# A change to a kernel

A Trainium2 kernel in raw Bass. Each change is traced through the code before it is run; then its result is given, and at the end why.

## The inputs

The reference program's inputs, by name, type and shape:

~~~text
x: float32 [2, 1024, 256]
cond_1024: float32 [2, 256]
L0_attn_Wq: float32 [256, 256]
L0_attn_Wk: float32 [256, 256]
L0_attn_Wv: float32 [256, 256]
L0_attn_conv_q: float32 [256, 4]
L0_attn_conv_k: float32 [256, 4]
L0_attn_conv_v: float32 [256, 4]
L0_attn_Wb: float32 [256, 4]
L0_attn_fir_s: float32 [256, 3]
L0_attn_fir_m: float32 [256, 15]
L0_attn_fir_l: float32 [256, 64]
L0_attn_gW1: float32 [5376, 512]
L0_attn_gb1: float32 [512]
L0_attn_gW2: float32 [512, 20]
L0_attn_gb2: float32 [20]
L0_attn_log_tau: float32 [4]
L0_attn_eps_logit: float32 [4, 5]
L0_attn_norm_w: float32 [64]
L0_attn_Wo: float32 [256, 256]
L0_cond2_W: float32 [256, 512]
L0_cond2_b: float32 [256]
L0_cond2_alpha: float32 [256]
L0_ffn_gate_w: float32 [8, 256]
L0_ffn_gate_b: float32 [8]
L0_ffn_w1: float32 [8, 1024, 256]
L0_ffn_b1: float32 [8, 1024]
L0_ffn_w2: float32 [8, 256, 1024]
L0_ffn_b2: float32 [8, 256]
~~~

## The kernel

This version passes the check below. Parts that the changes do not touch are left out, as marked.

~~~python
from collections import namedtuple
from contextlib import ExitStack
import numpy as np
import concourse.bass as bass
from concourse import mybir
F32 = mybir.dt.float32
ALU = mybir.AluOpType
ACT = mybir.ActivationFunctionType
AX = mybir.AxisListType
P = 128
B, T, D = 2, 1024, 256
C = D // P
J = C * B
H, DV = 4, 64
NP = 5
NS = 4
SUB = 4
DT = 0.001
PER_DT = float(np.float32(1) / np.float32(DT))
KQ = 4
FIR = (3, 15, 64)
FPAD = max(FIR)
CH = 64
CHUNKS = T // CH
HF = 512
E, EH = 8, 1024
N = 512
SEG = 128
BLOCKS = B * T // P + E - 1
BAND_M = CH - FIR[1] + 1
EARLY = 3
# ... lines 32 to 34 left out
def load_and_spike(nc, d, m):
# ... lines 36 to 38 left out
    UNITS = PARTS * J
    RING = J
    HALF = float(1.5 * 2 ** 23)
    I16 = mybir.dt.int16
    with ExitStack() as own:
        sb = lambda n, s, t=F32: own.enter_context(nc.sbuf_tensor("spike_" + n, s, t))
        sem = lambda n: m.early.enter_context(nc.semaphore("spike_" + n))
# ... lines 46 to 63 left out
        pick = sb("pick", [P, 2 * P])
# ... lines 65 to 76 left out
        w_in = [sem(f"gate_w_in{i}") for i in range(2)]
# ... lines 78 to 102 left out
        def _(act):
# ... lines 104 to 116 left out
            def first_count(u):
# ... lines 118 to 121 left out
                nc.scalar.activation(count[i][:, 2:].rearrange("p (t s) -> p s t", s=SUB), line[u % 2][:], ACT.Relu,
                                     bias=mid[:]).then_inc(rounded, 1)
# ... lines 124 to 159 left out
        def _(pe):
            pe.wait_ge(x_in, 5 * 16)
            for ch in range(CHUNKS):
                pe.wait_ge(w_in[ch % 2], 16 * (ch // 2 + 1))
                for i in range(W_CHUNK):
                    pair, a = divmod(ch * W_CHUNK + i, NS // 2)
                    at = P - 64 * a - pair
# ... lines 167 to 172 left out
        def _(dve):
# ... lines 174 to 238 left out
            with dve.If(wrong > 0):
                nc.vector.tensor_copy(v, v0[:]).then_inc(exact, 1)
                with dve.Fori(0, T) as t:
                    for k in range(SUB):
                        at = t * (6 * SUB + 1) + (6 * k + 1)
                        dve.wait_ge(exact, at)
                        nc.vector.scalar_tensor_tensor(u, m.xT[:, :, bass.ds(t, 1)].rearrange("p j o -> p (j o)"),
                                                       0.0, v, ALU.max, ALU.bypass).then_inc(exact, 1)
                        dve.wait_ge(exact, at + 1)
                        nc.vector.scalar_tensor_tensor(u, u, DT, v, ALU.mult, ALU.add).then_inc(exact, 1)
                        dve.wait_ge(exact, at + 2)
                        nc.vector.tensor_scalar(n, u, HALF, HALF, ALU.add, ALU.subtract).then_inc(exact, 1)
                        dve.wait_ge(exact, at + 3)
                        nc.vector.tensor_tensor(more, n, u, ALU.is_gt).then_inc(exact, 1)
                        dve.wait_ge(exact, at + 4)
                        nc.vector.tensor_tensor(s, n, more, ALU.subtract).then_inc(exact, 1)
                        dve.wait_ge(exact, at + 5)
                        nc.vector.tensor_tensor(v, u, s, ALU.subtract).then_inc(exact, 1)
                    nc.vector.tensor_scalar(m.hs[:, :, bass.ds(t, 1)].rearrange("p j o -> p (j o)"), s, PER_DT, None,
                                            ALU.mult).then_inc(exact, 1)
            dve.wait_ge(joined, 4)
def project(nc, d, m):
    with ExitStack() as own:
        sb = lambda n, s: own.enter_context(nc.sbuf_tensor("proj_" + n, s, F32))
        sem = lambda n: m.middle.enter_context(nc.semaphore("proj_" + n))
        w = sb("wqkv", [P, 3, C, D])
        wc = sb("wconv", [P, 3, C, KQ])
        wb4 = sb("wb4", [P, C, H])
# ... lines 267 to 316 stand in the diff
                for n in range(HALVES):
                    for k in range(C):
                        last = nc.tensor.matmul(pj[u % 2][:, n * N:(n + 1) * N], w[:, i, k, c * P:(c + 1) * P],
# ... lines 320 to 338 stand in the diff
            nc.gpsimd.memset(m.v[:, :, 0:FPAD], 0.0).then_inc(padded, 1)
            pool.wait_ge(padded, 2)
        @block.scalar
        def _(act):
            def silu(u):
                i, j = UNITS[u]
                act.wait_ge(conv_ready, u + 1)
# ... lines 346 to 399 stand in the diff
    G = 4
    PER = N // P
    STEP = PER * G
    STEPS = D // STEP
    RING = 3
    S_TAPS = FIR[0]
    with ExitStack() as own:
        sb = lambda n, s: own.enter_context(nc.sbuf_tensor("fir_" + n, s, F32))
        sem = lambda n: m.middle.enter_context(nc.semaphore("fir_" + n))
        vt = sb("vt", [P, WINDOWS, D])
        band = [sb(f"band{i}", [P, 2, STEP, CH]) for i in range(RING - 1)]
# ... lines 411 to 413 left out
        v_bank, y_bank, z_bank, s_bank = (
            [own.enter_context(nc.psum_tensor(f"fir_{n}_bank{i}", [P, N], F32)) for i in range(2)] for n in "vyzs")
        (taps_in, cleared, v_psum, vt_ready, short_step, short_ready, y_psum, y_ready, z_psum, z_ready, s_psum,
         s_ready, v_path) = map(sem, (
             "taps_in", "cleared", "v_psum", "vt_ready", "short_step", "short_ready", "y_psum", "y_ready", "z_psum",
             "z_ready", "s_psum", "s_ready", "v_path"))
        band_in = [sem(f"band_in{i}") for i in range(RING)]
# ... lines 421 to 425 left out
        LONG_AT = (2, 1)
        block = own.enter_context(nc.Block())
        @block.sync
        def _(sp):
            sp.dma_start(taps[:], d.fir_s.rearrange("(c p) n -> p c n", p=P)).then_inc(taps_in, 16)
            for s in range(STEPS):
# ... lines 432 to 436 left out
                now = slice(s * STEP, (s + 1) * STEP)
# ... lines 438 to 451 left out
        def _(pe):
            for i in range(V_BANKS):
                if i >= 2:
                    pe.wait_ge(vt_ready, i - 1)
                for w in range(2 * i, 2 * i + 2):
                    b, t0 = w // CHUNKS, w % CHUNKS * CH
                    for c in range(C):
                        at = w % 2 * D + c * P
# ... lines 460 to 473 left out
            def turned(n):
# ... lines 475 to 481 left out
            def short_turned(i):
# ... lines 483 to 485 left out
                for a in range(2 * i, 2 * i + 2):
                    b, t0 = divmod(a * P, T)
                    for c in range(C):
                        at = a % 2 * D + c * P
# ... lines 490 to 499 left out
        def _(act):
# ... lines 501 to 508 left out
            for n in range(STEPS):
# ... lines 510 to 512 left out
                nc.scalar.copy(y[n % 2], y_bank[n % 2][:]).then_inc(y_ready, 1)
# ... lines 514 to 517 left out
        def _(dve):
            dve.wait_ge(taps_in, 16)
            for j in range(J):
                out = short[:, j, :]
                nc.vector.tensor_scalar(out, m.v[:, j, FPAD - S_TAPS + 1:FPAD - S_TAPS + 1 + T], taps[:, j // B, 0:1], None,
                                        ALU.mult).then_inc(short_step, 1)
            for k in range(1, S_TAPS):
                off = FPAD - S_TAPS + 1 + k
                for j in range(J):
                    out = short[:, j, :]
                    dve.wait_ge(short_step, (k - 1) * J + j + 1)
                    nc.vector.scalar_tensor_tensor(out, m.v[:, j, off:off + T], taps[:, j // B, k:k + 1], out, ALU.mult,
                                                   ALU.add).then_inc(short_step if k < S_TAPS - 1 else short_ready, 1)
            dve.wait_ge(short_ready, J)
            for n in range(STEPS):
                dve.wait_ge(z_psum, n + 1)
                for f in range(2):
                    for half in range(2):
                        to = m.path[half * CH:(half + 1) * CH, :, LONG_AT[f], n * STEP:(n + 1) * STEP]
                        z = z_bank[n % 2][f * CH:(f + 1) * CH].rearrange("p (r q i h) -> p i r q h", r=PER, q=G, h=2)
                        nc.vector.tensor_copy(to.rearrange("p i (r q) -> p i r q", q=G),
                                              z[:, :, :, :, half]).then_inc(z_ready, 1)
            dve.wait_ge(z_ready, 4 * STEPS)
def attend(nc, d, m):
    g = m.mix
    PH = NP * H
# ... lines 544 to 556 stand in the diff
        tmp = sb("mix_tmp", [P, 4, PH])
# ... lines 558 to 566 stand in the diff
        bank = lambda n: own.enter_context(nc.psum_tensor("delta_" + n, [P, N], F32))
        wide = lambda x: x[:, 0:J * CH].rearrange("p (j t) -> p j t", j=J)
# ... lines 569 to 583 stand in the diff
                                max(n - FROM + 1, 0) * EARLY_TILES // (CHUNKS - FROM))
        block = own.enter_context(nc.Block())
        @block.sync
        def _(sp):
            sp.dma_start(upto[:], d.c_upto).then_inc(upto_in, 16)
            sp.dma_start(raw_in[:, 0, 0:H], d.log_tau.partition_broadcast(P)).then_inc(g.small_in, 16)
            sp.dma_start(raw_in[:, 1, :], d.eps_logit.rearrange("h p -> (h p)").partition_broadcast(P)).then_inc(g.small_in, 16)
            sp.wait_ge(g.w1s_scaled, 1)
            sp.dma_start(m.w1s[31:32, :], d.gb1.unsqueeze(0)).then_inc(g.b1_in, 16)
            sp.wait_ge(inv_scaled, 2)
            sp.dma_start(g.w1h[:], d.gW1[0:D, :].rearrange("(c p) n -> p c n", p=P)).then_inc(g.w1h_in, 16)
            sp.wait_ge(g.b1_in, 16)
            sp.wait_ge(g.w1h_in, 16)
        @block.gpsimd
        def _(pool):
            for e in range(2):
                nc.gpsimd.memset(tt[blk(e, 1), :, 0:BLK], 0.0).then_inc(cleared, 1)
            pool.wait_ge(cleared, 2)
            nc.gpsimd.memset(g.st[:], 0.0).then_inc(g.st_set, 1)
# ... lines 603 to 656 stand in the diff
                for j in range(J):
                    for e in range(2):
                        last = nc.tensor.matmul(out[hd(e), j, :], lhs(e, j), rhs(e, j), start=(start and j == 0),
                                                stop=True, skip_group_check=True)
                if done is not None:
                    last.then_inc(done, 1)
            def turned_k(n):
                if n:
                    pe.wait_ge(kt_ready, n)
                by_pair(k_bank, lambda e, j: m.k[hd(e), j, now(n)], lambda e, j: m.eye[hd(e), hd(e)], True, k_psum)
# ... lines 667 to 670 left out
            def rest_v(n):
                i, half = divmod(n, 2)
                for e in range(2):
                    v = m.path[hd(half), :, NP - 1, :].rearrange("p (b i) (c e v) -> p i e c b v", b=B, c=C, e=2)[:, i, e]
                    last = nc.tensor.matmul(r_bank[hd(e)].rearrange("p (c b) v -> p c b v", b=B), m.eye[hd(half), hd(half)], v,
                                            start=True, stop=True, skip_group_check=True)
                if n == 0:
                    last.then_inc(r_psum, 1)
            def rest_k(n):
                pe.wait_ge(state_ready, n)
                by_pair(r_bank, lambda e, j: m.k[hd(e), j, now(n)], lambda e, j: state[n % 2][hd(e), j, :], False, r_psum)
# ... lines 682 to 688 stand in the diff
                    pe.wait_ge(o_ready, 2 * n)
                    by_pair(o_bank, lambda e, j: m.q[hd(e), j, now(n)], lambda e, j: state[n % 2][hd(e), j, :], True, None)
            def new_state(n):
                pe.wait_ge(us_ready, n + 1)
                pe.wait_ge(kt_ready, n + 1)
                by_pair(s_bank, lambda e, j: kt[n % 2][hd(e), j, :], lambda e, j: us[n % 2][hd(e), j, :], n == 0, s_psum)
            def output_local(n):
                pe.wait_ge(loc_ready, n + 1)
                by_pair(o_bank, lambda e, j: loc[n % 2][hd(e), j, :], lambda e, j: us[n % 2][hd(e), j, :], n == 0, o_psum)
            raws(0)
            raws(1)
            pe.wait_ge(upto_in, 16)
            turned_k(0)
            local(0)
            pe.wait_ge(cleared, 2)
# ... lines 704 to 706 left out
            for n in range(CHUNKS):
# ... lines 708 to 718 left out
                else:
                    pe.wait_ge(us_ready, n + 1)
                output_local(n)
                if n == HALF - 3:
                    mids(1)
                if n == HALF - 2:
                    lows(1)
        @block.scalar
# ... lines 727 to 739 stand in the diff
                for g in range(MIDS):
                    act.wait_ge(mid_psum, h * MIDS + g + 1)
                    for e in range(2):
                        nc.scalar.mul(mid[blk(e, 1), g * CJ // MIDS:(g + 1) * CJ // MIDS, :].rearrange("p x c -> p (x c)"),
                                      p_bank[g][blk(e, 1), :], -1.0).then_inc(mid_ready, 1)
            def low_out(h):
                for g in range(MIDS):
                    act.wait_ge(low_psum, h * MIDS + g + 1)
                    for e in range(2):
# ... lines 749 to 768 stand in the diff
            raw_out(0)
            raw_out(1)
            act.wait_ge(g.small, 2)
            nc.scalar.activation(tmp[:, 1, 0:H], tmp[:, 0, 0:H], ACT.Exp, scale=-1.0).then_inc(g.soft_exp, 1)
            act.wait_ge(g.soft_exp, 1)
            nc.scalar.activation(tmp[:, 2, 0:H], tmp[:, 1, 0:H], ACT.Ln, bias=m.ones[:, 0:1]).then_inc(g.soft_exp, 1)
            nc.scalar.activation(tmp[:, 3, :], raw_in[:, 1, :], ACT.Sigmoid).then_inc(g.soft_exp, 1)
# ... lines 776 to 782 stand in the diff
                nc.scalar.copy(rest[n % 2][:], r_bank).then_inc(rest_ready, 1)
                if n + 1 < CHUNKS:
                    kt_out(n + 1)
                act.wait_ge(u_psum, n + 1)
                nc.scalar.copy(us[n % 2][:], u_bank).then_inc(us_ready, 1)
                if n < CHUNKS - 1:
                    act.wait_ge(s_psum, n + 1)
                    nc.scalar.copy(state[(n + 1) % 2][:], s_bank).then_inc(state_ready, 1)
                act.wait_ge(o_psum, n + 1)
                for e in range(2):
                    to = m.path[hd(half), :, NP - 2, :].rearrange("p (b i) (c e v) -> p i e c b v", b=B, c=C, e=2)[:, i, e]
                    nc.scalar.mul(to, o_bank[hd(e)].rearrange("p (c b) v -> p c b v", b=B), -1.0).then_inc(o_ready, 1)
                for a in early(n):
                    square(a)
                if n == HALF - 3:
# ... lines 798 to 823 stand in the diff
                dve.wait_ge(set_, 2 * h + 2)
            def grow(h, q):
                left, w = BLK - 1 - q, q + 1
                more = grown[:, 0:left * w].rearrange("p (i c) -> p i c", c=w)
                if q:
                    dve.wait_ge(inv_ready, h * (BLK - 1) + q)
                nc.vector.tensor_tensor(more, below[:, q + 1:, q].unsqueeze(2).broadcast_to([P, left, w]),
                                        inv[:, q, 0:w].unsqueeze(1).broadcast_to([P, left, w]), ALU.mult).then_inc(grown_ready, 1)
                dve.wait_ge(grown_ready, h * (BLK - 1) + q + 1)
                nc.vector.tensor_tensor(inv[:, q + 1:, 0:w], inv[:, q + 1:, 0:w], more, ALU.subtract).then_inc(inv_ready, 1)
            def send(h):
                dve.wait_ge(inv_ready, (h + 1) * (BLK - 1))
                nc.vector.tensor_tensor(inv[:], inv[:], beta[:].unsqueeze(1).broadcast_to([P, BLK, BLK]),
                                        ALU.mult).then_inc(inv_scaled, 1)
# ... lines 838 to 848 stand in the diff
                                        ALU.mult).then_inc(loc_ready, 1)
            def sums(a):
                at = lambda x: g.st[:, a, x:x + EARLY * H]
                by_head = lambda x: x.rearrange("q n (h v) -> q (n h) v", v=DV)
                nc.vector.tensor_reduce(at(0), by_head(m.path[:, a, 0:EARLY]), AX.X, ALU.add)
                nc.vector.tensor_reduce(at(64), by_head(m.path[:, a, 0:EARLY]), AX.X, ALU.add, apply_absolute_value=True)
                dve.wait_ge(g.sq_ready, a + 1)
                nc.vector.tensor_reduce(at(32), by_head(sq[:, a % 2]), AX.X, ALU.add).then_inc(g.sums, 1)
            def temperature():
                tau = raw_in[:, 0, 0:H]
                dve.wait_ge(g.small_in, 32)
                nc.vector.tensor_scalar(tmp[:, 1, 0:H], tau, -1.0, None, ALU.mult).then_inc(g.small, 1)
                dve.wait_ge(g.small, 1)
                nc.vector.tensor_tensor(tmp[:, 0, 0:H], tmp[:, 1, 0:H], tau, ALU.max).then_inc(g.small, 1)
            def mix_constants():
# ... lines 864 to 866 left out
                nc.vector.scalar_tensor_tensor(tau, tau, 0.0, tmp[:, 2, 0:H], ALU.max, ALU.add).then_inc(g.small, 1)
                nc.vector.tensor_scalar(g.eps[:], tmp[:, 3, :], 0.2, None, ALU.mult).then_inc(g.small, 1)
                dve.wait_ge(g.small, 4)
                nc.vector.tensor_scalar(tau, tau, 0.5, None, ALU.add).then_inc(g.small, 1)
                nc.vector.tensor_reduce(tmp[:, 1, 0:H], of(g.eps[:]), AX.X, ALU.add).then_inc(g.small, 1)
                dve.wait_ge(g.small, 6)
                nc.vector.reciprocal(tmp[:, 0, 0:H], tau).then_inc(g.small, 1)
                nc.vector.tensor_scalar(tmp[:, 2, 0:H], tmp[:, 1, 0:H], -1.0, 1.0, ALU.mult, ALU.add).then_inc(g.small, 1)
                dve.wait_ge(g.small, 8)
                nc.vector.tensor_copy(of(g.itau[:]), tmp[:, 0, 0:H].unsqueeze(2).broadcast_to([P, H, NP])).then_inc(g.small, 1)
                nc.vector.tensor_copy(of(g.keep[:]), tmp[:, 2, 0:H].unsqueeze(2).broadcast_to([P, H, NP])).then_inc(g.small, 1)
                nc.vector.tensor_scalar(m.w1s[0:96, :], m.w1s[0:96, :], 1.0 / DV, None, ALU.mult).then_inc(g.w1s_scaled, 1)
# ... lines 879 to 888 left out
            for n in range(1, CHUNKS):
                if n <= 4:
                    for q in range((n - 1) * SLICE, min(n * SLICE, BLK - 1)):
                        grow(1, q)
                if n == 4:
                    send(1)
                local(n)
                if n == FROM:
                    mix_constants()
                    dve.wait_ge(g.st_set, 2)
# ... lines 899 to 905 stand in the diff
    PH = NP * H
    sb = lambda n, s: life.enter_context(nc.sbuf_tensor("mix_" + n, s, F32))
    sem = lambda n: m.whole.enter_context(nc.semaphore("mix_" + n))
    g.st = sb("st", [P, B * T // P, P])
    g.w1h = sb("w1h", [P, C, HF])
    g.itau = sb("itau", [P, PH])
    g.eps = sb("eps", [P, PH])
    g.keep = sb("keep", [P, PH])
    g.small_in, g.w1h_in, g.w1s_scaled, g.b1_in, g.st_set, g.small, g.soft_exp, g.sq_ready, g.sums = map(sem, (
        "small_in", "w1h_in", "w1s_scaled", "b1_in", "st_set", "small", "soft_exp", "early_sq", "early_sums"))
    m.mix = g
def mix(nc, d, m):
    TILES = N // P
    CHUNKS = B * T // N
    PH = NP * H
    g = m.mix
    with ExitStack() as own:
        sb = lambda n, s: own.enter_context(nc.sbuf_tensor("mix_" + n, s, F32))
        sem = lambda n: m.whole.enter_context(nc.semaphore("mix_" + n))
        sq = sb("path_sq", [P, 2, NP, D])
# ... lines 926 to 932 left out
        top = sb("top", [P, TILES * H])
# ... lines 934 to 975 left out
        def _(act):
            def square(a):
                if a >= 2:
                    act.wait_ge(s.sq_sums, a - 1)
                now = late(a)
# ... lines 981 to 990 left out
            def norm(n):
                act.wait_ge(s.sq_sums, TILES * (n + 1))
                st = g.st[:, n * TILES:(n + 1) * TILES]
                nc.scalar.activation(st[:, :, 96:96 + PH], st[:, :, 32:32 + PH], ACT.Sqrt,
                                     bias=m.tiny[:]).then_inc(s.norm_ready, 1)
# ... lines 996 to 1081 left out
        def _(dve):
            def sums(a):
                now = late(a)
                at = lambda x: g.st[:, a, x:x + PH].rearrange("q (p h) -> q p h", h=H)[:, now.start:]
                x = path(a)[:, now.start:].rearrange("q p (h v) -> q p h v", v=DV)
                nc.vector.tensor_reduce(at(0), x, AX.X, ALU.add)
                nc.vector.tensor_reduce(at(64), x, AX.X, ALU.add, apply_absolute_value=True)
                dve.wait_ge(s.sq_ready, a + 1)
                nc.vector.tensor_reduce(at(32), sq[:, a % 2, now.start:].rearrange("q p (h v) -> q p h v", v=DV), AX.X,
                                        ALU.add).then_inc(s.sq_sums, 1)
# ... lines 1092 to 1169 left out
def recur(nc, d, m):
    SWEEPS, TOL = 7, 1.6e-5
    HALVES = T // N
    UNITS = B * HALVES * C
    ALL = SWEEPS * UNITS
    with ExitStack() as own:
        sb = lambda n, s: own.enter_context(nc.sbuf_tensor("recur_" + n, s, F32))
        sem = lambda n: m.whole.enter_context(nc.semaphore("recur_" + n))
        wg = sb("wg", [P, 2 * C, D])
        bias = sb("bias_g", [P, C])
# ... lines 1180 to 1200 left out
        RING = 4
# ... lines 1202 to 1211 left out
        def at(u):
# ... lines 1213 to 1278 left out
        def _(act):
            act.wait_ge(s.w_in, W_IN)
            for u in range(UNITS):
                b, t0, c = unit(u)
                j = c * B + b
                nc.scalar.activation(state[0][:, j, 1 + t0:1 + t0 + N], m.xT[:, j, t0:t0 + N], ACT.Tanh,
                                     scale=0.5).then_inc(s.h_ready, 1)
            for u in range(UNITS):
                b, t0, c = unit(u)
                act.wait_ge(s.zw_psum, u + 1)
                nc.scalar.activation(zw[:, c * B + b, t0:t0 + N], bank[u][:], ACT.Identity,
                                     bias=bias[:, c:c + 1]).then_inc(s.zw_ready, 1)
# ... lines 1291 to 1298 left out
            def slope(u):
# ... lines 1300 to 1306 left out
                nc.scalar.activation(out, out, ACT.Identity, bias=leak[:, c:c + 1],
                                     scale=leak_neg[:, c:c + 1]).then_inc(s.j_ready, 1)
# ... lines 1309 to 1406 left out
def experts(nc, d, m, out):
    TOK = B * T
    TILES = TOK // P
    K2 = EH // P
    with ExitStack() as own:
        sb = lambda n, s: own.enter_context(nc.sbuf_tensor("moe_" + n, s, F32))
        sem = lambda n: m.whole.enter_context(nc.semaphore("moe_" + n))
# ... lines 1414 to 1420 left out
        before = sb("before", [P, P])
# ... lines 1422 to 1427 left out
        top = sb("x_top", [P, TILES])
# ... lines 1429 to 1442 left out
        upto = sb("upto", [P, BLOCKS, E])
        eid = sb("eid", [P, BLOCKS])
        eid_i = own.enter_context(nc.sbuf_tensor("eid_i", [1, BLOCKS], I32))
        RING = 4
        row = sb("row", [P, RING, D])
# ... lines 1448 to 1468 left out
        def tokens(x, a, c):
            b, t0 = divmod(a * P, T)
            off = x.shape[2] - T
# ... lines 1472 to 1519 left out
        def _(pe):
# ... lines 1521 to 1572 left out
            def turn_hidden(g):
                for n in range(2):
                    pe.wait_ge(s.hid_ready, g * 2 + (n + 1))
                    for k in range(K2 // 2):
                        kk = n * (K2 // 2) + k
# ... lines 1578 to 1716 left out
                if g:
                    y_out(g - 1)
            y_out(BLOCKS - 1)
def constants():
    eye = np.eye(P, dtype=np.float32)
    i = np.arange(P)
    row, col = i[:, None], i[None, :]
    upto = -(row[:, 0:1] % CH <= col[0:1, 0:CH]).astype(np.float32)
# ... lines 1725 to 1735 stand in the diff
            "c_starts": np.tile(P * np.arange(BLOCKS + 1, dtype=np.float32), (P, 1)),
            "c_line": np.tile(np.arange(P, dtype=np.float32), (P, 1)),
            "c_tokens": (P * np.arange(B * T // P, dtype=np.float32)[None, :] + np.arange(P)[:, None]).astype(np.float32),
            "c_order": np.tile(np.arange(E, 0, -1, dtype=np.float32), (P, 1))}
def bands(taps):
    k = taps.shape[1]
    at = np.arange(P)[:, None] - CH - np.arange(CH)[None, :] + k - 1
    inside = (at >= 0) & (at < k)
    return np.where(inside, taps[:, np.clip(at, 0, k - 1)], np.float32(0)).transpose(1, 0, 2)
def layer_kernel(nc, ins, out):
    d = namedtuple("Inputs", ins)(**ins)
    with ExitStack() as ctx:
        def sb(name, shape, life=ctx):
            return life.enter_context(nc.sbuf_tensor(name, shape, F32))
# ... lines 1750 to 1753 left out
        m.eye = sb("eye", [P, P])
        m.ones = sb("ones", [P, P])
        m.eps6 = sb("eps6", [P, 1])
# ... lines 1757 to 1762 left out
            m.hs = sb("hs", [P, J, T], attn)
# ... lines 1764 to 1781 left out
                m.beta = sb("beta", [P, CHUNKS, J], delta)
# ... lines 1783 to 1826 left out
~~~

## The check

Each version is built for the chip and then run in the instruction-level simulator with its race detector on. The run must end, and the outputs must be finite and agree with the reference within bounds. A version can fail by a data race, a semaphore race, a deadlock, NaN or inf, wrong values, a read of memory that it has not written, or a refusal by the build. The simulator fills memory that was never written with NaN and refuses most reads of bytes that still belong to an earlier tile. The race detector takes semaphore waits and drains, with what follows from them, as order. Queue order serves between TensorE's matmuls and transposes, except in the row-tile case below; on another engine it does not order a compute instruction's write after an earlier compute instruction's read, whatever the distance. It also counts as data races, when nothing orders them, two engines on one PSUM bank and 32-partition quadrant, reads included; two matmuls from different row tiles of one tiling mode into one bank and quadrant; and two Pool instructions in which different Q7 cores both read or both write the same 16 partitions, the cores being counted from each operand's start partition. A wait on an engine's compute instruction covers its earlier compute instructions. Most reads of SBUF or PSUM bytes last written under another tensor's name are refused, padding included.

## Change 1, to the kernel above

~~~diff
--- before.py
+++ after.py
@@ -267,50 +267,65 @@
         pre = sb("pre", [P, 2, KQ - 1 + T])
         y = sb("y", [P, 2, T])
         sq = sb("sq", [P, 2, T])
-        pick = sb("pick", [P, 2 * P])
-        ROWS = 48
-        GROUPS = 2 * J * (T // N)
-        spread = m.mix.st[0:ROWS]
-        nrm = sb("nrm", [ROWS, N])
-        rn = sb("rn", [ROWS, N])
+        HALVES = T // N
+        GROUPS = J * HALVES
+        heads = sb("heads", [P, 2, 32])
+        spread = m.mix.st[:].rearrange("p a n -> p (a n)")[:, 0:GROUPS * P].rearrange("p (g n) -> p g n", n=P)
+        nrm = sb("nrm", [P, N])
+        rn = [sb(f"rn{i}", [P, N]) for i in range(2)]
         pj = [own.enter_context(nc.psum_tensor(f"pj{i}", [P, T], F32)) for i in range(2)]
-        ps = own.enter_context(nc.psum_tensor("ps", [P, N], F32))
+        ps = [own.enter_context(nc.psum_tensor(f"ps{i}", [P, N], F32)) for i in range(2)]
         pb = [own.enter_context(nc.psum_tensor(f"pb{i}", [P, N], F32)) for i in range(2)]
-        (w_in, padded, proj_ready, pre_ready, conv_step, conv_ready, silu_ready, sq_ready,
+        (w_in, small_in, spread_in, padded, proj_ready, pre_ready, tap_ready, conv_step, conv_ready, silu_ready, sq_ready,
          sum_ready, root_ready, rn_ready, spread_psum, unit_ready, beta_psum, beta_ready) = map(sem, (
-             "w_in", "padded", "proj_ready", "pre_ready", "conv_step", "conv_ready", "silu_ready",
-             "sq_ready", "sum_ready", "root_ready", "rn_ready", "spread_psum", "unit_ready", "beta_psum",
+             "w_in", "small_in", "spread_in", "padded", "proj_ready", "pre_ready", "tap", "conv_step", "conv_ready",
+             "silu_ready", "sq_ready", "sum_ready", "root_ready", "rn_ready", "spread_psum", "unit_ready", "beta_psum",
              "beta_ready"))
-        m.done_in_project = [w_in, padded, proj_ready, pre_ready, conv_step, conv_ready, silu_ready, sq_ready, sum_ready,
-                             root_ready, rn_ready, spread_psum, unit_ready, beta_psum, beta_ready]
-        UNITS = [(i, j) for i in range(3) for j in range(J)]
-        HALVES = T // N
+        m.done_in_project = [w_in, small_in, spread_in, padded, proj_ready, pre_ready, tap_ready, conv_step, conv_ready,
+                             silu_ready, sq_ready, sum_ready, root_ready, rn_ready, spread_psum, unit_ready, beta_psum,
+                             beta_ready]
+        UNITS = [(i, j) for i in (1, 0, 2) for j in range(J)]
+        LENGTHS = (m.k, m.q)
         NORMED = 2 * J
-        LAG = 2
         TILES = T // P
+        ROOT_AT = (6, 9)
+        SPREAD_AT = {7: (0, 4), 8: (4, 8), 10: (8, 12), 11: (12, 16)}
+        BETA_AT = {u: range((u - 1) * B * TILES // 6, u * B * TILES // 6) for u in range(1, 7)}
         dst = [lambda j: m.q[:, j, :], lambda j: m.k[:, j, :], lambda j: m.v[:, j, FPAD:]]
         block = own.enter_context(nc.Block())
         @block.sync
         def _(sp):
             for x in m.done_with:
                 sp.sem_clear(x)
-            for i, (a, cw) in enumerate(((d.Wq, d.conv_q), (d.Wk, d.conv_k), (d.Wv, d.conv_v))):
-                sp.dma_start(w[:, i], a.rearrange("(c p) n -> p c n", p=P)).then_inc(w_in, 16)
-                sp.dma_start(wc[:, i], cw.rearrange("(c p) n -> p c n", p=P)).then_inc(w_in, 16)
-            sp.dma_start(wb4[:], d.Wb.rearrange("(c p) n -> p c n", p=P)).then_inc(w_in, 16)
-            sp.dma_start(pick[:], d.c_pick).then_inc(w_in, 16)
-            sp.dma_start(spread, d.c_spread).then_inc(w_in, 16)
+            sp.dma_start(w[:, 1], d.Wk.rearrange("(c p) n -> p c n", p=P)).then_inc(w_in, 16)
+            for i, cw in enumerate((d.conv_q, d.conv_k, d.conv_v)):
+                sp.dma_start(wc[:, i], cw.rearrange("(c p) n -> p c n", p=P)).then_inc(small_in, 16)
+            sp.dma_start(wb4[:], d.Wb.rearrange("(c p) n -> p c n", p=P)).then_inc(small_in, 16)
+            sp.dma_start(heads[:], d.c_heads).then_inc(small_in, 16)
+            sp.dma_start(w[:, 0], d.Wq.rearrange("(c p) n -> p c n", p=P)).then_inc(w_in, 16)
+            sp.dma_start(w[:, 2], d.Wv.rearrange("(c p) n -> p c n", p=P)).then_inc(w_in, 16)
+            sp.dma_start(spread, d.c_spread).then_inc(spread_in, 16)
         @block.tensor
         def _(pe):
-            pe.wait_ge(w_in, 9 * 16)
             def sums(u):
-                pe.wait_ge(sq_ready, u + 1)
-                for n in range(HALVES):
-                    g = u * HALVES + n
-                    last = nc.tensor.matmul(ps[0:ROWS, :], pick[:, P - g:P - g + ROWS], sq[:, u % 2, n * N:(n + 1) * N],
-                                            start=(g == 0), stop=(g == GROUPS - 1))
+                i = u // J
+                pe.wait_ge(sq_ready, u + 2)
+                for x in (u, u + 1):
+                    for n in range(HALVES):
+                        at = (x % 2 * HALVES + n) * 32
+                        last = nc.tensor.matmul(ps[i][at:at + 32, :], heads[:, u % J // 2, :], sq[:, x % 2, n * N:(n + 1) * N],
+                                                start=(u % J == 0), stop=True, skip_group_check=True)
                 last.then_inc(sum_ready, 1)
+            def betas(tiles):
+                for a in tiles:
+                    b, i = divmod(a, TILES)
+                    for k in range(C):
+                        last = nc.tensor.matmul(pb[0][:, a * H:(a + 1) * H], m.hs[:, k * B + b, i * P:(i + 1) * P],
+                                                wb4[:, k, :], start=(k == 0), stop=(k == C - 1))
+                last.then_inc(beta_psum, 1)
             for u, (i, j) in enumerate(UNITS):
+                if u % J == 0:
+                    pe.wait_ge(w_in, 16 if u == 0 else 48)
                 if u >= 2:
                     pe.wait_ge(pre_ready, u - 1)
                 c, b = divmod(j, B)
@@ -320,19 +335,23 @@
                                                 m.hs[:, k * B + b, n * N:(n + 1) * N],
                                                 start=(k == 0), stop=(k == C - 1))
                 last.then_inc(proj_ready, 1)
-                if LAG <= u < LAG + NORMED:
-                    sums(u - LAG)
-            pe.wait_ge(rn_ready, 1)
-            for g in range(GROUPS):
-                if g >= 2:
-                    pe.wait_ge(unit_ready, g - 1)
-                nc.tensor.matmul(pb[g % 2][:], spread[:, g, :], rn[:], start=True, stop=True).then_inc(spread_psum, 1)
-            for a in range(B * TILES):
-                b, i = divmod(a, TILES)
-                for k in range(C):
-                    last = nc.tensor.matmul(ps[:, a * H:(a + 1) * H], m.hs[:, k * B + b, i * P:(i + 1) * P], wb4[:, k, :],
-                                            start=(k == 0), stop=(k == C - 1))
-            last.then_inc(beta_psum, 1)
+                if u in BETA_AT:
+                    if u == 1:
+                        pe.wait_ge(small_in, 5 * 16)
+                    betas(BETA_AT[u])
+                if u in (3, 5, 7, 9):
+                    sums(u - 3)
+                if u in SPREAD_AT:
+                    for g in range(*SPREAD_AT[u]):
+                        which = g // GROUPS
+                        if g == 0:
+                            pe.wait_ge(spread_in, 16)
+                            pe.wait_ge(beta_ready, 4)
+                        pe.wait_ge(rn_ready, which + 1)
+                        if g >= 2:
+                            pe.wait_ge(unit_ready, g - 1)
+                        nc.tensor.matmul(pb[g % 2][:], spread[:, g % GROUPS, :], rn[which][:], start=True,
+                                         stop=True).then_inc(spread_psum, 1)
         @block.gpsimd
         def _(pool):
             nc.gpsimd.memset(pre[:, :, 0:KQ - 1], 0.0).then_inc(padded, 1)
@@ -346,54 +365,64 @@
                 nc.scalar.activation(dst[i](j), y[:, u % 2, :], ACT.Silu).then_inc(silu_ready, 1)
                 if u < NORMED:
                     if u >= 2:
-                        act.wait_ge(sum_ready, u - 1)
+                        act.wait_ge(sum_ready, u // 2)
                     act.wait_ge(silu_ready, u + 1)
                     nc.scalar.activation(sq[:, u % 2, :], dst[i](j), ACT.Square).then_inc(sq_ready, 1)
-            for u in range(len(UNITS)):
+            act.wait_ge(small_in, 5 * 16)
+            act.wait_ge(padded, 1)
+            for u, (i, j) in enumerate(UNITS):
+                c = j // B
                 act.wait_ge(proj_ready, u + 1)
                 if u >= 2:
                     act.wait_ge(conv_ready, u - 1)
                 nc.scalar.copy(pre[:, u % 2, KQ - 1:], pj[u % 2][:]).then_inc(pre_ready, 1)
+                act.wait_ge(pre_ready, u + 1)
+                if u >= 2:
+                    act.wait_ge(silu_ready, u - 1)
+                nc.scalar.activation(y[:, u % 2, :], pre[:, u % 2, 0:T], ACT.Copy, scale=wc[:, i, c, 0:1]).then_inc(tap_ready, 1)
                 if u:
                     silu(u - 1)
-                if u == LAG + NORMED:
-                    act.wait_ge(sum_ready, NORMED)
-                    nc.scalar.activation(nrm[:], ps[0:ROWS, :], ACT.Sqrt, bias=m.eps6[0:ROWS, :]).then_inc(root_ready, 1)
+                if u in ROOT_AT:
+                    which = ROOT_AT.index(u)
+                    act.wait_ge(sum_ready, 2 * which + 2)
+                    if which:
+                        act.wait_ge(rn_ready, 1)
+                    nc.scalar.activation(nrm[:], ps[which][:], ACT.Sqrt, bias=m.eps6[:]).then_inc(root_ready, 1)
+                if u == 6:
+                    act.wait_ge(beta_psum, len(BETA_AT))
+                    by_head = pb[0][:, 0:B * TILES * H].rearrange("p (b i c e) -> p i c b e", b=B, i=TILES, c=C)
+                    for e in range(2):
+                        for half in range(2):
+                            to = m.beta[e * DV:(e + 1) * DV].rearrange("p (i h) (c b) -> p i h c b", h=2, b=B)
+                            nc.scalar.activation(to[:, :, half], by_head[half * DV:(half + 1) * DV, :, :, :, e],
+                                                 ACT.Sigmoid).then_inc(beta_ready, 1)
             silu(len(UNITS) - 1)
-            act.wait_ge(beta_psum, 1)
-            by_head = ps[:, 0:B * TILES * H].rearrange("p (b i c e) -> p i c b e", b=B, i=TILES, c=C)
-            for e in range(2):
-                for half in range(2):
-                    to = m.beta[e * DV:(e + 1) * DV].rearrange("p (i h) (c b) -> p i h c b", h=2, b=B)
-                    nc.scalar.activation(to[:, :, half], by_head[half * DV:(half + 1) * DV, :, :, :, e],
-                                         ACT.Sigmoid).then_inc(beta_ready, 1)
             act.wait_ge(silu_ready, len(UNITS))
-            act.wait_ge(beta_ready, 4)
         @block.vector
         def _(dve):
-            dve.wait_ge(w_in, 9 * 16)
+            dve.wait_ge(small_in, 5 * 16)
             dve.wait_ge(padded, 1)
             for u, (i, j) in enumerate(UNITS):
                 c = j // B
+                out = y[:, u % 2, :]
                 dve.wait_ge(pre_ready, u + 1)
-                if u >= 2:
-                    dve.wait_ge(silu_ready, u - 1)
-                out = y[:, u % 2, :]
-                nc.vector.tensor_scalar(out, pre[:, u % 2, 0:T], wc[:, i, c, 0:1], None, ALU.mult).then_inc(conv_step, 1)
+                dve.wait_ge(tap_ready, u + 1)
                 for k in range(1, KQ):
-                    dve.wait_ge(conv_step, (KQ - 1) * u + k)
+                    if k > 1:
+                        dve.wait_ge(conv_step, (KQ - 2) * u + k - 1)
                     nc.vector.scalar_tensor_tensor(out, pre[:, u % 2, k:k + T], wc[:, i, c, k:k + 1], out,
                                                    ALU.mult, ALU.add).then_inc(conv_step if k < KQ - 1 else conv_ready, 1)
-                if u == LAG + NORMED:
-                    dve.wait_ge(root_ready, 1)
-                    nc.vector.reciprocal(rn[:], nrm[:]).then_inc(rn_ready, 1)
-            for g in range(GROUPS):
-                u, n = divmod(g, HALVES)
-                i, j = UNITS[u]
-                dve.wait_ge(spread_psum, g + 1)
-                x = (m.q, m.k)[i][:, j, n * N:(n + 1) * N]
-                nc.vector.tensor_tensor(x, x, pb[g % 2][:], ALU.mult).then_inc(unit_ready, 1)
-            dve.wait_ge(unit_ready, GROUPS)
+                if u in ROOT_AT:
+                    which = ROOT_AT.index(u)
+                    dve.wait_ge(root_ready, which + 1)
+                    nc.vector.reciprocal(rn[which][:], nrm[:]).then_inc(rn_ready, 1)
+                if u in SPREAD_AT:
+                    for g in range(*SPREAD_AT[u]):
+                        which, at = divmod(g, GROUPS)
+                        dve.wait_ge(spread_psum, g + 1)
+                        x = LENGTHS[which][:, at // HALVES, at % HALVES * N:(at % HALVES + 1) * N]
+                        nc.vector.tensor_tensor(x, x, pb[g % 2][:], ALU.mult).then_inc(unit_ready, 1)
+            dve.wait_ge(unit_ready, 2 * GROUPS)
 def fir(nc, d, m):
     TILES = B * T // P
     WINDOWS = B * CHUNKS
@@ -544,13 +573,12 @@
     HALF = CHUNKS // 2
     CJ = HALF * J
     BLK = CH // 2
-    PER = N // BLK
+    PER = N // CH
     with ExitStack() as own:
         sb = lambda n, s: own.enter_context(nc.sbuf_tensor("delta_" + n, s, F32))
         sem = lambda n: m.whole.enter_context(nc.semaphore("delta_" + n))
         upto = sb("upto", [P, CH])
-        raw = [sb(f"raw{h}", [P, 2, CJ, BLK]) for h in range(2)]
-        diag, off = ([x[:, i] for x in raw] for i in range(2))
+        raw = [sb(f"raw{h}", [P, CJ, CH]) for h in range(2)]
         below = g.w1h[:].rearrange("p c n -> p (c n)").rearrange("p (i q) -> p i q", q=BLK)
         inv = sb("inv", [P, BLK, BLK])
         raw_in = sb("temperature", [P, 2, PH])
@@ -558,9 +586,8 @@
         grown = sb("grown", [P, BLK * BLK // 2])
         beta = sb("beta_blk", [P, BLK])
         top = sb("top", [P, CJ, BLK])
-        turned = sb("turned", [P, CJ, BLK])
         mid = sb("mid", [P, CJ, BLK])
-        sq = raw[0][:].rearrange("p a x t -> p (a x t)")[:, 0:2 * EARLY * D].rearrange("p (i n v) -> p i n v", i=2, n=EARLY)
+        sq = raw[0][:].rearrange("p x t -> p (x t)")[:, 0:2 * EARLY * D].rearrange("p (i n v) -> p i n v", i=2, n=EARLY)
         tt = m.xT[:].rearrange("p j t -> p (j t)").rearrange("p (x i) -> p x i", i=CH)
         loc, kt, rest, us, state = ([sb(f"{n}{i}", [P, J, CH]) for i in range(2)]
                                     for n in ("loc", "kt", "rest", "us", "state"))
@@ -569,15 +596,15 @@
         p_bank = [bank(f"p_bank{i}") for i in range(2)]
         k_bank, l_bank, r_bank, u_bank, s_bank, o_bank = (
             wide(bank(n)) for n in ("k_bank", "l_bank", "r_bank", "u_bank", "s_bank", "o_bank"))
-        (upto_in, cleared, raw_psum, diag_ready, turned_ready, raw_ready, moved, scaled, set_, grown_ready, inv_ready, inv_scaled, tt_ready,
+        (upto_in, cleared, raw_psum, raw_ready, moved, scaled, set_, grown_ready, inv_ready, inv_scaled, tt_ready,
          top_ready, mid_psum, mid_ready, low_psum, low_ready, k_psum, kt_ready, l_psum, loc_ready, r_psum, rest_ready,
          u_psum, us_ready, s_psum, state_ready, o_psum, o_ready) = map(sem, (
-             "upto_in", "cleared", "raw_psum", "diag", "turned", "raw_ready", "moved", "scaled", "set", "grown", "inv", "inv_scaled",
+             "upto_in", "cleared", "raw_psum", "raw_ready", "moved", "scaled", "set", "grown", "inv", "inv_scaled",
              "tt", "top", "mid_psum", "mid", "low_psum", "low", "k_psum", "kt", "l_psum", "loc", "r_psum", "rest",
              "u_psum", "us", "s_psum", "state", "o_psum", "o"))
         hd = lambda e: slice(e * CH, (e + 1) * CH)
         blk = lambda e, x: slice(e * CH + x * BLK, e * CH + (x + 1) * BLK)
-        RAWS = CJ * BLK // N
+        RAWS = CJ // PER
         MIDS = CJ * BLK // N
         FROM = 5
         early = lambda n: range(max(n - FROM, 0) * EARLY_TILES // (CHUNKS - FROM),
@@ -603,54 +630,43 @@
             pool.wait_ge(g.st_set, 1)
             nc.gpsimd.memset(g.st[:, :, 31:32], 1.0).then_inc(g.st_set, 1)
             pool.wait_ge(g.st_set, 2)
-            for h in range(2):
-                pool.wait_ge(turned_ready, h + 1)
-                for x in range(2):
-                    nc.gpsimd.tensor_copy(tt[blk(1, x), h * CJ:(h + 1) * CJ, x * BLK:(x + 1) * BLK],
-                                          turned[blk(1, x)]).then_inc(tt_ready, 1)
         @block.tensor
         def _(pe):
             now = lambda n: slice(n * CH, (n + 1) * CH)
             def raws(h):
-                def product(to, use, row, col):
+                for g in range(RAWS):
+                    use = h * RAWS + g
+                    if use >= 2:
+                        pe.wait_ge(raw_ready, use - 1)
                     for x in range(PER):
                         n, j = divmod(use * PER + x, J)
                         for e in range(2):
-                            side = lambda b: m.k[hd(e), j, n * CH + b * BLK:n * CH + (b + 1) * BLK]
-                            last = nc.tensor.matmul(to[blk(e, row), x * BLK:(x + 1) * BLK], side(row), side(col),
-                                                    start=(x == 0), stop=True, skip_group_check=True)
-                    return last
-                for g in range(RAWS):
-                    use = h * RAWS + g
-                    if use:
-                        pe.wait_ge(diag_ready, use)
-                    product(p_bank[0], use, 0, 0)
-                    product(p_bank[0], use, 1, 1).then_inc(raw_psum, 1)
-                    if use:
-                        pe.wait_ge(raw_ready, 2 * use)
-                    product(p_bank[1], use, 0, 1).then_inc(raw_psum, 1)
+                            kk = m.k[hd(e), j, now(n)]
+                            last = nc.tensor.matmul(p_bank[g % 2][hd(e), x * CH:(x + 1) * CH], kk, kk, start=(x == 0),
+                                                    stop=True, skip_group_check=True)
+                    last.then_inc(raw_psum, 1)
             def mids(h):
-                pe.wait_ge(top_ready, h + 1)
-                pe.wait_ge(raw_ready, 2 * 2 * RAWS)
+                pe.wait_ge(top_ready, 2 * h + 2)
+                pe.wait_ge(raw_ready, 2 * RAWS)
                 if h:
                     pe.wait_ge(low_ready, 2 * MIDS)
                 for g in range(MIDS):
                     for x in range(CJ // MIDS):
                         cj = g * CJ // MIDS + x
                         for e in range(2):
-                            last = nc.tensor.matmul(p_bank[g][blk(e, 1), x * BLK:(x + 1) * BLK], off[h][blk(e, 0), cj, :],
+                            last = nc.tensor.matmul(p_bank[g][blk(e, 1), x * BLK:(x + 1) * BLK], raw[h][blk(e, 0), cj, BLK:],
                                                     top[blk(e, 0), cj, :], start=(x == 0), stop=True,
                                                     skip_group_check=True)
                     last.then_inc(mid_psum, 1)
             def lows(h):
-                pe.wait_ge(turned_ready, h + 1)
+                pe.wait_ge(tt_ready, 4 * h + 4)
                 for g in range(MIDS):
                     pe.wait_ge(mid_ready, 2 * (h * MIDS + g) + 2)
                     for x in range(CJ // MIDS):
                         cj = g * CJ // MIDS + x
                         for e in range(2):
                             last = nc.tensor.matmul(p_bank[g][blk(e, 0), x * BLK:(x + 1) * BLK], mid[blk(e, 1), cj, :],
-                                                    turned[blk(e, 1), cj, :], start=(x == 0), stop=True,
+                                                    tt[blk(e, 1), h * CJ + cj, BLK:], start=(x == 0), stop=True,
                                                     skip_group_check=True)
                     last.then_inc(low_psum, 1)
             def by_pair(out, lhs, rhs, start, done):
@@ -682,7 +698,6 @@
             def change(n):
                 pe.wait_ge(rest_ready, n + 1)
                 pe.wait_ge(low_ready, 2 * MIDS * (n // HALF + 1))
-                pe.wait_ge(tt_ready, 4 * (n // HALF + 1))
                 by_pair(u_bank, lambda e, j: tt[hd(e), n * J + j, :], lambda e, j: rest[n % 2][hd(e), j, :], True, u_psum)
             def output_state(n):
                 if n:
@@ -727,13 +742,9 @@
         def _(act):
             def raw_out(h):
                 for g in range(RAWS):
-                    now = slice(g * PER, (g + 1) * PER)
-                    act.wait_ge(raw_psum, 2 * (h * RAWS + g) + 1)
-                    nc.scalar.copy(diag[h][:, now, :].rearrange("p x t -> p (x t)"), p_bank[0][:]).then_inc(diag_ready, 1)
-                    act.wait_ge(raw_psum, 2 * (h * RAWS + g) + 2)
-                    for e in range(2):
-                        nc.scalar.copy(off[h][blk(e, 0), now, :].rearrange("p x t -> p (x t)"),
-                                       p_bank[1][blk(e, 0), :]).then_inc(raw_ready, 1)
+                    act.wait_ge(raw_psum, h * RAWS + g + 1)
+                    nc.scalar.copy(raw[h][:, g * PER:(g + 1) * PER, :].rearrange("p x t -> p (x t)"),
+                                   p_bank[g % 2][:]).then_inc(raw_ready, 1)
             def mid_out(h):
                 if h:
                     act.wait_ge(low_psum, MIDS)
@@ -749,20 +760,13 @@
                         at = h * CJ + g * CJ // MIDS
                         nc.scalar.copy(tt[blk(e, 0), at:at + CJ // MIDS, BLK:],
                                        p_bank[g][blk(e, 0), :].rearrange("p (x i) -> p x i", i=BLK)).then_inc(low_ready, 1)
-            def tt_out(h):
-                act.wait_ge(turned_ready, h + 1)
-                if h == 0:
-                    act.wait_ge(cleared, 2)
-                for x in range(2):
-                    nc.scalar.copy(tt[blk(0, x), h * CJ:(h + 1) * CJ, x * BLK:(x + 1) * BLK],
-                                   turned[blk(0, x)]).then_inc(tt_ready, 1)
             def kt_out(n):
                 act.wait_ge(k_psum, n + 1)
                 nc.scalar.mul(kt[n % 2][:], k_bank, -1.0).then_inc(kt_ready, 1)
             def square(a):
                 if a == 0:
                     act.wait_ge(mid_psum, MIDS)
-                    act.wait_ge(moved, 1)
+                    act.wait_ge(moved, 4)
                 if a >= 2:
                     act.wait_ge(g.sums, a - 1)
                 nc.scalar.activation(sq[:, a % 2], m.path[:, a, 0:EARLY], ACT.Square).then_inc(g.sq_ready, 1)
@@ -776,7 +780,6 @@
             kt_out(0)
             mid_out(0)
             low_out(0)
-            tt_out(0)
             for n in range(CHUNKS):
                 i, half = divmod(n, 2)
                 act.wait_ge(r_psum, n + 1)
@@ -798,26 +801,29 @@
                     mid_out(1)
                 if n == HALF - 2:
                     low_out(1)
-                    tt_out(1)
             act.wait_ge(o_ready, 2 * CHUNKS)
         @block.vector
         def _(dve):
             dve.wait_ge(upto_in, 16)
             GROW = 2 * (BLK - 1)
             def fetch(h):
-                dve.wait_ge(diag_ready, RAWS * (h + 1))
+                dve.wait_ge(raw_ready, RAWS * (h + 1))
                 if h:
                     dve.wait_ge(inv_scaled, 1)
-                nc.vector.transpose(below, diag[h].rearrange("p n i -> p i n")).then_inc(moved, 1)
+                for e in range(2):
+                    for x in range(2):
+                        nc.vector.transpose(below[blk(e, x)].rearrange("p i q -> p i q"),
+                                            raw[h][blk(e, x), :, x * BLK:(x + 1) * BLK].rearrange("p n i -> p i n")
+                                            ).then_inc(moved, 1)
                 nc.vector.transpose(beta[:], m.beta[:, h * HALF:(h + 1) * HALF, :].rearrange("p n j -> p (n j)")
                                     ).then_inc(moved, 1)
                 if h:
-                    dve.wait_ge(turned_ready, 1)
-                    dve.wait_ge(top_ready, 1)
+                    dve.wait_ge(tt_ready, 4)
+                    dve.wait_ge(top_ready, 2)
                 nc.vector.memset(inv[:], 0.0).then_inc(set_, 1)
                 dve.wait_ge(set_, 2 * h + 1)
                 nc.vector.memset(inv[:].rearrange("p i c -> p (i c)")[:, ::BLK + 1], 1.0).then_inc(set_, 1)
-                dve.wait_ge(moved, 2 * (h + 1))
+                dve.wait_ge(moved, 5 * (h + 1))
                 nc.vector.tensor_tensor(below[:], below[:], beta[:].unsqueeze(2).broadcast_to([P, BLK, BLK]),
                                         ALU.mult).then_inc(scaled, 1)
                 dve.wait_ge(scaled, h + 1)
@@ -838,11 +844,13 @@
                 dve.wait_ge(inv_scaled, h + 1)
                 if h:
                     dve.wait_ge(mid_psum, MIDS)
-                nc.vector.transpose(top[:].rearrange("p n c -> p c n"), inv[:].rearrange("p r c -> p c r")).then_inc(top_ready, 1)
-                if h:
-                    dve.wait_ge(low_psum, MIDS)
-                    dve.wait_ge(tt_ready, 4)
-                nc.vector.transpose(turned[:].rearrange("p n r -> p r n"), inv[:]).then_inc(turned_ready, 1)
+                for e in range(2):
+                    nc.vector.transpose(top[blk(e, 0)].rearrange("p n c -> p c n"),
+                                        inv[blk(e, 0)].rearrange("p r c -> p c r")).then_inc(top_ready, 1)
+                for e in range(2):
+                    for x in range(2):
+                        nc.vector.transpose(tt[blk(e, x), h * CJ:(h + 1) * CJ, x * BLK:(x + 1) * BLK].rearrange("p n r -> p r n"),
+                                            inv[blk(e, x)]).then_inc(tt_ready, 1)
             def local(n):
                 dve.wait_ge(l_psum, n + 1)
                 nc.vector.tensor_tensor(loc[n % 2][:], l_bank, upto[:].unsqueeze(1).broadcast_to([P, J, CH]),
@@ -899,7 +907,7 @@
                 for a in early(n):
                     sums(a)
             dve.wait_ge(loc_ready, CHUNKS)
-            dve.wait_ge(turned_ready, 2)
+            dve.wait_ge(tt_ready, 8)
             dve.wait_ge(g.sums, EARLY_TILES)
 def mix_room(nc, m, life):
     g = Shared()
@@ -1725,11 +1733,15 @@
     pick = np.zeros((P, 2 * P), np.float32)
     pick[0:DV, P] = 1
     pick[DV:P, P + 32] = 1
-    spread = np.zeros((48, 4 * C * B, P), np.float32)
-    for g in range(4 * C * B):
-        spread[g, g, 0:DV] = 1
-        spread[32 + g, g, DV:P] = 1
-    return {"c_eye": eye, "c_pick": pick, "c_spread": spread, "c_upto": upto,
+    heads = np.zeros((P, 2, 32), np.float32)
+    spread = np.zeros((P, 2 * J, P), np.float32)
+    for e in range(2):
+        mine = slice(e * DV, (e + 1) * DV)
+        for r in range(2):
+            heads[mine, r, 2 * r + e] = 1
+        for g in range(2 * J):
+            spread[g % 4 * 32 + 2 * (g // 4) + e, g, mine] = 1
+    return {"c_eye": eye, "c_pick": pick, "c_heads": heads, "c_spread": spread, "c_upto": upto,
             "c_before": (row < col).astype(np.float32),
             "c_edges": np.tile(P * np.arange(B * T // P, dtype=np.float32), (P, 1)),
             "c_ids": np.tile(np.arange(BLOCKS, dtype=np.float32), (P, 1)),
~~~

### Trace

1. Inventory, in diff order.
- `project` setup: `heads`, `spread` view of `m.mix.st`, `nrm`, `rn[2]`, `ps[2]`; semaphores `small_in`, `spread_in`, `tap_ready`; unit order (1, 0, 2).
- `project` sync: Wk, Wq and Wv increment `w_in`; five small loads increment `small_in`; `c_spread` increments `spread_in`.
- `project` tensor: `sums` into `ps[i]` quadrants, `betas` into `pb[0]`, spreads inside the unit loop.
- `project` scalar: first tap by `ACT.Copy`, Sqrt at units 6 and 9, betas at 6.
- `project` vector: taps 1 to 3, reciprocals and scaling inside the loop.
- `attend`: one `raw[h]` of `[P, CJ, CH]`; `diag`, `off` and `turned` removed; per-block transposes write straight into `tt`.
- `constants`: `c_heads` and a new `c_spread`.

2. Banks and the sum layout. `pj` takes 4 banks, `ps` 2 and `pb` 2, which makes 8. In `sums(0)`, x = 0, 1 and n = 0, 1 give `at` = 0, 32, 64, 96, each with start true in its own quadrant. `sums(2)` has start false and adds row pair 2, 3 through `heads[:, 1, :]`. The Trainium skill's PSUM page says `first_mm` clears bits per bank and written quadrant, so the four starts do not disturb each other. M = 32 fills each quadrant, so Sqrt over all of `ps[which][:]` reads written rows. `c_spread` row `g % 4 * 32 + 2 * (g // 4) + e` matches quadrant `j % 2 * 2 + n` and row `2 * (j // 2) + e` for g = 2j + n. The layout is consistent.

3. Does the interleaving stall? PE unit 3 runs `sums(0)`, needing `sq_ready` 2, which ACT gives in iteration 2. ACT iteration 3 runs `silu(2)` and waits `sum_ready` 1, reachable because PE's projection 3 and `sums(0)` come before. `silu(4)` needs 2 from `sums(2)` at PE unit 5, whose `sq_ready` 4 comes from ACT iteration 4. At unit 6 ACT takes `sum_ready` 2, and `beta_psum` 6 arrives after `betas` at unit 6 (tile bounds 0, 2, 5, 8, 10, 13, 16). PE unit 7 then gets `beta_ready` 4 and `rn_ready` 1. At units 9 to 11, `sum_ready` 4, `rn_ready` 2 and `unit_ready` up to 14 are all reachable. No cycle appears.

4. Buffers in `project`. Can the ACT tap overwrite `y` early? At u = 2 it waits `silu_ready` 1, so `silu(0)` has read it. Can copy u overwrite `pre` while tap u-2 still reads? ACT waits `conv_ready` u-1; that DVE work waited `tap_ready` u-1, so the tap completed. `conv_step` rises by 2 per unit; k = 2 waits 2u+1 and k = 3 waits 2u+2, both right. `nrm` is rewritten at unit 9 only after `rn_ready` 1. `pb[0]` passes from betas to spreads through `beta_ready` 4, and later by `unit_ready` g-1. The scaled `m.k` had its Square readers finished, because `root_ready` follows `sum_ready` 2. These close.

5. The loads. The sync queue issues
`sp.dma_start(w[:, 1], ...).then_inc(w_in, 16)`, then without any wait between them `w[:, 0]` and `w[:, 2]`, both also `.then_inc(w_in, 16)`. Is each wait on these semaphores for the full total? `small_in`: five DMAs, and PE, ACT and DVE each wait `5 * 16`; full. `spread_in`: one DMA, wait 16; full. `w_in`: `pe.wait_ge(w_in, 16 if u == 0 else 48)`. Three DMAs make 48, so the later waits (u = 4 and 8) are full, but the first waits for 16 of 48.

6. What can satisfy `w_in >= 16` at u = 0? Does the sync queue make Wk finish first? Nothing holds Wq or Wv back: the instructions between are four small DMAs on the same queue, with no `sp.wait_ge`. The Trainium skill's DMA page states that completion is not FIFO per issuing engine, and that two in-flight DMAs sharing a semaphore let a wait for the first DMA's share pass on the second's increments before the first has landed. So 16 may be made of contributions from Wk, Wq and Wv. The first projection matmul, reading `w[:, 1, k, ...]`, would then start with Wk not proved landed. The replaced code waited for its full `9 * 16`, so it had no such partial wait. In `attend`, `g.small_in` has two DMAs and is waited at 32, also the full total; `w_in` is the one partial threshold here. The check's rule names exactly a wait that different increments can meet. This is a fault on every schedule of issue, because nothing orders the increments.

7. `attend`, raw products. CJ = 32, `PER` = 8, `RAWS` = 4. Uses 0 to 7 alternate `p_bank[g % 2]`; use 2 waits `raw_ready` 1, so the bank two uses back is evacuated. Total `raw_ready` is 8, matching `2 * RAWS` in `mids`. The two e products use row tiles 0 and 64, but write partitions 0..63 and 64..127, so they share no quadrant.

8. `attend`, removed `turned`. `top_ready` rises 2 per half and `tt_ready` 4; waits `2 * h + 2`, `4 * h + 4` and the final 8 agree. DVE writes `tt[blk(e, x), ..., x*BLK:...]`, Pool zeroes `tt[blk(e, 1), :, 0:BLK]`, and ACT fills `tt[blk(e, 0), ..., BLK:]`; these are disjoint. `change` lost its `tt_ready` wait, but PE already waited for it in `lows`. `moved` is 5 per half; `square(0)` waits 4, covering the four reads of `raw[0]`, and `mid_psum` covers the PE reads. `inv` is reset for h = 1 after `tt_ready` 4 and `top_ready` 2. Closed.

9. Operand legality. `ACT.Copy` with `scale=wc[:, i, c, 0:1]` is an SBUF `[P, 1]` pointer scale, an operand that the Trainium skill gives ACTIVATE in general; the special Copy handling is not detailed. It stays a small residual doubt about the build.

10. Weighing. The layout, the interleaving and `attend` hold on the printed lines. The partial wait on `w_in` does not: its threshold of 16 can be met by any of three unordered DMAs, and it guards the first PE read. The forecast is a semaphore race at that wait; the same lines also leave the read of `w[:, 1]` unordered with its DMA, so a data race report is the nearest alternative.

Verdict before the run: it fails with a semaphore race (chance of passing: 12 in 100).

### Result

The version failed with a semaphore race.

~~~text
SemaphoreRace: PE (I-675) waits for semaphore $132 proj_w_in >= 16, which can be met by SP (I-663) (incremented it to 16) and also by SP (I-670) (incremented it to 48): on hardware the wait may pass after either.
~~~

## Trying a fix

Steps 5 and 6 found it: PE I-675 is the `w_in` wait for 16 at u = 0, and SP I-663 and I-670 both feed $132. `w_in` must count Wk alone; Wq and Wv can join the other late load on `spread_in`, awaited at 48, without another semaphore.

~~~diff
--- before.py
+++ after.py
@@ -303,6 +303,6 @@
             sp.dma_start(wb4[:], d.Wb.rearrange("(c p) n -> p c n", p=P)).then_inc(small_in, 16)
             sp.dma_start(heads[:], d.c_heads).then_inc(small_in, 16)
-            sp.dma_start(w[:, 0], d.Wq.rearrange("(c p) n -> p c n", p=P)).then_inc(w_in, 16)
-            sp.dma_start(w[:, 2], d.Wv.rearrange("(c p) n -> p c n", p=P)).then_inc(w_in, 16)
+            sp.dma_start(w[:, 0], d.Wq.rearrange("(c p) n -> p c n", p=P)).then_inc(spread_in, 16)
+            sp.dma_start(w[:, 2], d.Wv.rearrange("(c p) n -> p c n", p=P)).then_inc(spread_in, 16)
             sp.dma_start(spread, d.c_spread).then_inc(spread_in, 16)
         @block.tensor
@@ -325,6 +325,8 @@
                 last.then_inc(beta_psum, 1)
             for u, (i, j) in enumerate(UNITS):
-                if u % J == 0:
-                    pe.wait_ge(w_in, 16 if u == 0 else 48)
+                if u == 0:
+                    pe.wait_ge(w_in, 16)
+                if u == J:
+                    pe.wait_ge(spread_in, 3 * 16)
                 if u >= 2:
                     pe.wait_ge(pre_ready, u - 1)
@@ -346,5 +348,5 @@
                         which = g // GROUPS
                         if g == 0:
-                            pe.wait_ge(spread_in, 16)
+                            pe.wait_ge(spread_in, 3 * 16)
                             pe.wait_ge(beta_ready, 4)
                         pe.wait_ge(rn_ready, which + 1)
~~~

`w_in` now has one DMA and a wait for its 16. `spread_in` has three, and both PE waits ask for all 48, so no subset can meet either. The wait at u = 4 precedes every read of Wq and, in program order, of Wv. It also waits for `c_spread`, which depends on no PE work, so no cycle arises. The main risk is a second fault hidden behind the early stop, perhaps in `attend` or in a left-out line. Chance of passing: 83 in 100.

The patched version passed the check.

The pass confirms that `w_in` with one DMA and `spread_in` awaited at 48 remove the race; the patched version was not run on a chip. It cures the fault but orders more than needed: unit 4 now also waits for `c_spread`, and the later `spread_in` wait is redundant. "`w_in` must count Wk alone" is too strong: a wait for all 48 on `w_in` at u = 0, or `sp.wait_ge(w_in, 16)` before the Wq load, would also remove the race.

## Why change 1 failed

The deciding rule is in the check's message and in the Trainium skill's DMA page: completion is not FIFO per issuing engine, and DMAs in flight on one semaphore can satisfy a wait meant for the first. Before the change, the full wait for `9 * 16` protected the first projection.

A chip would be exposed: by that page, engine completions of the later loads can fill the count while Wk is partly unlanded, so the matmul could read stale weights. Not run on a chip.

The trace in hindsight. The trace's forecast was right. Steps 5 and 6 decided it.
Step 6 is false in "four small DMAs": three `wc` loads, `wb4` and `heads` make five between the Wk and Wq loads, as step 5 counts, and this does not change the forecast. Its "The check's rule names exactly" is also too strong, since the check lists a semaphore race without defining it. Its "one partial threshold here" holds among the DMA semaphores; `act.wait_ge(padded, 1)` and `dve.wait_ge(padded, 1)` also wait for one of two increments, but those come from Pool memsets, and both waits pass in the patched version.
The patched version, which keeps the rest of the change, settles step 9's doubt about the `ACT.Copy` scale, for the build and the simulator, and bears out in the simulator what steps 2 to 4, 7 and 8 conclude.
The data race named as nearest alternative comes from the same lines, and the patched version shows none.

To carry over. When one full wait over a group of loads is split so that work can start after the first, check for each wait that every increment it does not count is ordered after the wait or after the increments that it counts; DMAs issued in order on one queue need not complete in order.
